# A change to a kernel

A Trainium2 kernel in raw Bass. Each change is traced through the code before it is run; then its result is given, and at the end why.

## The inputs

From the reference program:

~~~python
kernel_name = 'mk_decoder_preln_d2_seqx_r8_765c23'
~~~

The reference program's inputs, by name, type and shape:

~~~text
x: float32 [16, 64, 128]
ctx_1024: float32 [16, 64, 128]
fside_BxSx4_0: float32 [16, 64, 4]
L0_attn_Wr: float32 [1024, 128]
L0_attn_br: float32 [1024]
L0_attn_Wk: float32 [1024, 128]
L0_attn_bk: float32 [1024]
L0_attn_Wv: float32 [1024, 128]
L0_attn_bv: float32 [1024]
L0_attn_Wo: float32 [128, 1024]
L0_attn_bo: float32 [128]
L0_attn_time_decay: float32 [1024]
L0_attn_U: float32 [1024]
L0_xattn_Wq: float32 [1024, 128]
L0_xattn_bq: float32 [1024]
L0_xattn_Wk: float32 [1024, 128]
L0_xattn_bk: float32 [1024]
L0_xattn_Wv: float32 [1024, 128]
L0_xattn_bv: float32 [1024]
L0_xattn_Wo: float32 [128, 1024]
L0_xattn_bo: float32 [128]
L0_xattn_Wg: float32 [16, 8]
L0_xattn_bg: float32 [16]
L0_ffn_w_gate: float32 [384, 128]
L0_ffn_w_up: float32 [384, 128]
L0_ffn_w_down: float32 [128, 384]
L1_attn_W_qkv: float32 [128, 384]
L1_attn_b_qkv: float32 [384]
L1_xattn_Wq: float32 [128, 16, 8]
L1_xattn_Wk: float32 [128, 16, 8]
L1_xattn_Wv: float32 [128, 16, 8]
L1_xattn_Wo: float32 [16, 8, 128]
L1_ffn_rhs: float32 [128, 128]
~~~

## The kernel

This version passes the check below. Parts that the changes do not touch are left out, as marked.

~~~python
import math
from contextlib import ExitStack
import numpy as np
import concourse.bass as bass
from concourse import mybir
F32 = mybir.dt.float32
BF16 = mybir.dt.bfloat16
ALU = mybir.AluOpType
ACT = mybir.ActivationFunctionType
AX = mybir.AxisListType
P = 128
B, S, D = 16, 64, 128
TOK = B * S
HALF = TOK // 2
TILES = TOK // P
H = 16
NCH = 8
HID = 3
BLK = 32
LN_EPS = 1e-5
MAGIC = 12582912.0
QMAX16 = 32767.0
TWO_PI_HI = 6.28125
TWO_PI_LO = 2.0 * math.pi - 6.28125
PI_IN = 3.1415925
CONST_COLS = dict(ident=128, mean=128, t_rem=64, scan_mask=512, head_mask=8, half_mask=2, q_delta=16, pick=135, j_mask=8, phase=1,
                  turn=1)
PAR_COLS = dict(br=8, bk=8, bv=8, td=8, u=8, bo=1, xbq=8, xbk=8, xbv=8, xbo=1, bg=2, wg=16, abq=1, abk=1, abv=16,
                box_n=256)
def offsets(cols):
    at, found = 0, {}
    for name, n in cols.items():
        found[name] = (at, at + n)
        at += n
    return found, at
CONST_AT, CONST_N = offsets(CONST_COLS)
PAR_AT, PAR_N = offsets(PAR_COLS)
class Semaphores:
    pass
def build_program(nc, xT, ctxT, boxes, rkvo, par_in, const_in, xw_in, ffn_in, l1_in, out, g_scratch):
    with ExitStack() as ctx:
        def sb(name, shape, dt=F32):
            return ctx.enter_context(nc.sbuf_tensor(name, shape, dt))
        def sem(name):
            return ctx.enter_context(nc.semaphore(name))
        pA, pB, pC, pD = (ctx.enter_context(nc.psum_tensor(n, [P, 1024], F32)) for n in ("pA", "pB", "pC", "pD"))
        x = sb("x", [P, TOK])
        xn = sb("xn", [P, TOK])
# ... lines 49 to 54 left out
        ffn_w = sb("ffn_w", [P, 9 * P])
# ... lines 56 to 59 left out
        small = sb("small", [P, 256])
        arena_a = sb("arena_a", [P, 18752])
        arena_b = sb("arena_b", [P, 13000])
        def c(name):
            a, b = CONST_AT[name]
            return const[:, a:b]
        def p(name, i=None, n=1):
            a, b = PAR_AT[name]
            return par[:, a:b] if i is None else par[:, bass.ds(a + i, n)]
        ident, mean_w = c("ident"), c("mean")
        def carver(arena):
            at = [0]
            def carve(n):
                at[0] += n
                assert at[0] <= arena.shape[1], at[0]
                return arena[:, at[0] - n:at[0]]
            return carve
# ... lines 77 to 102 left out
        pt_x = [ca(1024).rearrange("p (c t) -> p c t", c=NCH) for _ in range(2)]
        on_x = [ca(1024) for _ in range(2)]
        ot_x = [ca(1024).rearrange("p (c t) -> p c t", c=NCH) for _ in range(2)]
        cf = carver(arena_b)
        gate = cf(HID * TOK)
        up = cf(HID * TOK)
        sig = cf(HID * TOK)
        fx = cf(TOK)
        wq_t = cf(9 * P)
        ffn_wT = cf(9 * P)
        wq_s = cf(36)
        wq_r = cf(36)
        cl = carver(arena_b)
        xb1 = [cl(P) for _ in range(2)]
        q1 = [cl(2 * P).rearrange("p (b g n) -> p b g n", b=2, g=2) for _ in range(2)]
        km1 = [cl(8 * P).rearrange("p (h t) -> p h t", h=8) for _ in range(2)]
        v1 = [[cl(H * 9).rearrange("p (c s d) -> p c s d", c=8, s=2) for _ in range(2)] for _ in range(2)]
        s1 = [cl(1024) for _ in range(2)]
        pt1 = [cl(1024).rearrange("p (c t) -> p c t", c=8) for _ in range(2)]
        on1 = [cl(P) for _ in range(2)]
        om1 = [cl(1024).rearrange("p (d j h) -> p d j h", d=8, j=8) for _ in range(2)]
        ot1 = [cl(P) for _ in range(2)]
        cq = carver(arena_a)
        xt = cq(TOK)
        xct = cq(TOK)
# ... lines 128 to 143 left out
        s.ffn_in = sem("ffn_in")
# ... lines 145 to 157 left out
        s.dve_step = sem("dve_step")
# ... lines 159 to 177 left out
        s.ln_rstd = sem("ln_rstd")
        s.ln_done = sem("ln_done")
# ... lines 180 to 213 left out
        s.s_done = sem("s_done")
        s.t_psum = sem("t_psum")
        s.pt_done = sem("pt_done")
        s.o_psum = sem("o_psum")
        s.o_inv = sem("o_inv")
        s.on_done = sem("on_done")
        s.to_psum = sem("to_psum")
        s.ot_done = sem("ot_done")
        s.wo_psum = sem("wo_psum")
        s.x2_done = sem("x2_done")
        s.ones_set = sem("ones_set")
        s.f_amax = sem("f_amax")
        s.f_tr = sem("f_tr")
        s.f_gmax = sem("f_gmax")
        s.f_bc = sem("f_bc")
        s.f_rec = sem("f_rec")
        s.f_q1 = sem("f_q1")
        s.f_q3 = sem("f_q3")
        s.w_q = sem("w_q")
        s.w_tr = sem("w_tr")
        s.w_done = sem("w_done")
        s.h_psum = sem("h_psum")
        s.h_done = sem("h_done")
        s.h_sig = sem("h_sig")
        s.h_o = sem("h_o")
        s.x3_done = sem("x3_done")
        s.xb_done = sem("xb_done")
        s.a_qk = sem("a_qk")
        s.a_q = sem("a_q")
        s.a_kd = sem("a_kd")
        s.a_vp = sem("a_vp")
# ... lines 245 to 283 left out
        def half(t, h):
            return t[:, h * HALF:(h + 1) * HALF]
        def heads(t, n=H):
            return t.rearrange("p (h k) -> p h k", h=n)
        def cols(t, n):
            return t.unsqueeze(2).to_broadcast([t.shape[0], t.shape[1], n])
        def rows(t, n):
            return t.unsqueeze(1).to_broadcast([t.shape[0], n, t.shape[1]])
        def o_place(cc):
            return (pD, 130 * cc) if cc < 3 else (pD, 512 + 130 * (cc - 3)) if cc < 6 else (pB, 512 + 130 * (cc - 6))
        block = ctx.enter_context(nc.Block())
        def run_steps(eng, step):
            step(0, 0, True, True, False, False)
            step(1, 1, True, True, True, False)
            with eng.Fori(2, TILES - 3, 2) as t:
                step(t, 0, True, True, True, True)
                step(t + 1, 1, True, True, True, True)
            step(TILES - 2, 0, True, True, True, True)
            step(TILES - 1, 1, False, True, True, True)
            step(TILES, 0, False, False, True, True)
            step(TILES + 1, 1, False, False, False, True)
        def run_tiles(eng, step):
            step(0, 0, False, True)
            with eng.Fori(1, TILES - 2, 2) as t:
                step(t, 1, True, True)
                step(t + 1, 0, True, True)
            step(TILES - 1, 1, True, False)
        def run_chunks(eng, step):
            for n in range(4):
                step(n, n // 2, n % 2, n // 2 % 2, True, n > 0, n)
            with eng.Fori(2, NCH - 1, 2) as ch:
                for j in range(4):
                    step(2 * ch + j, ch + j // 2, j % 2, j // 2 % 2, True, True, 99)
            step(2 * NCH, NCH, 0, 0, False, True, 99)
# ... lines 318 to 360 left out
        def _(pe):
            def mm(o, l, r, start=True, stop=True, **kw):
                return nc.tensor.matmul(o, l, r, start=start, stop=stop, **kw)
            def layer_norm(n, ready):
                ready()
                for h in range(2):
                    mm(half(pA, h), mean_w, half(x, h)).then_inc(s.ln_mean, 1)
                for h in range(2):
                    pe.wait_ge(s.ln_sq, 2 * n + h + 1)
                    mm(half(pB, h), mean_w, half(sq, h)).then_inc(s.ln_var, 1)
            def ready0():
                pe.wait_ge(s.x_in, 32)
                pe.wait_ge(s.const_in, 16)
# ... lines 374 to 410 left out
            pe.wait_ge(s.y_done, 2 * NCH)
            mm(half(pD, 1), w_o[1], y_sb[1], start=False, stop=False, skip_group_check=True).then_inc(s.o_acc, 1)
            layer_norm(1, lambda: pe.wait_ge(s.x1_done, 2))
            pe.wait_ge(s.xw_in, 16)
            wq, wk, wv, wo = (xw[:, 1024 * i:1024 * (i + 1)] for i in range(4))
# ... lines 416 to 418 left out
            pe.wait_ge(s.bo2_done, 1)
            pe.wait_ge(s.ln_done, 4)
            def x_q(t):
                for cc in range(NCH):
                    last = mm(pA[:, cc * P:(cc + 1) * P], wq[:, cc * P:(cc + 1) * P], xn[:, bass.ds(t * P, P)])
                last.then_inc(s.q_psum, 1)
            def x_k(t, u):
                pe.wait_ge(ctx_in[u], 8 * t + 16 - 8 * u)
                for cc in range(NCH):
                    last = mm(pC[:, cc * P:(cc + 1) * P], wk[:, cc * P:(cc + 1) * P], ctx_b[u])
                last.then_inc(s.kx_psum, 1)
            def x_v(t, u):
                pe.wait_ge(s.kx_done, 2 * t + 2)
                for sl in range(2):
                    last = mm(half(pC, sl), ctx_b[u], wv[:, 512 * sl:512 * sl + 512])
                last.then_inc(s.vx_psum, 1)
            def x_out_transposed(t, u):
                pe.wait_ge(s.on_done, t + 1)
                for cc in range(NCH):
                    last = nc.tensor.transpose(pB[:, cc * P:(cc + 1) * P], on_x[u][:, cc * P:(cc + 1) * P], ident)
                last.then_inc(s.to_psum, 1)
            def x_wo(t, u):
                pe.wait_ge(s.ot_done, t + 1)
                for cc in range(NCH):
                    last = mm(pD[:, 0:P], wo[:, cc * P:(cc + 1) * P], ot_x[u][:, cc, :], start=cc == 0, stop=cc == NCH - 1)
                last.then_inc(s.wo_psum, 1)
            def xattn(t, u, prev, nxt):
# ... lines 446 to 472 left out
                if prev:
                    pe.wait_ge(s.x2_done, t)
                for b in range(2):
                    for cc in range(NCH):
                        bank, at = o_place(cc)
                        last = mm(bank[64 * b:64 * b + 64, at:at + 130], pt_x[u][:, cc, 64 * b:64 * b + 64],
                                  v_bd[u][b][:, cc, :, :])
                last.then_inc(s.o_psum, 1)
            x_q(0)
            x_k(0, 0)
            x_v(0, 0)
            run_tiles(pe, xattn)
            x_out_transposed(TILES - 1, 1)
            x_wo(TILES - 1, 1)
            layer_norm(2, lambda: pe.wait_ge(s.x2_done, TILES))
            pe.wait_ge(s.w_q, 1)
            for j in range(9):
                dst = (pC, pD)[j // 8][:, (j % 8) * P:(j % 8 + 1) * P]
                last = nc.tensor.transpose(dst, wq_t[:, j * P:(j + 1) * P], ident)
            last.then_inc(s.w_tr, 1)
            def spread_max(n):
                pe.wait_ge(s.f_amax, n + 1)
                nc.tensor.transpose(pD[0:1, 512:640], small[:, 0:1], ident).then_inc(s.f_tr, 1)
                pe.wait_ge(s.f_gmax, n + 1)
                mm(pD[:, 640:641], ones_row, small[0:1, 1:2]).then_inc(s.f_bc, 1)
            ones_row = c("mean")[0:1, :]
            spread_max(0)
            pe.wait_ge(s.f_q3, 1)
            pe.wait_ge(s.w_done, 1)
            banks = [half(pA, 0), half(pA, 1), half(pB, 0), half(pB, 1), half(pC, 0), half(pC, 1)]
            for k in range(2):
                for j in range(2 * HID):
                    if k:
                        pe.wait_ge(s.h_done, j + 1)
                    mm(banks[j], ffn_wT[:, (k * HID + j // 2) * P:(k * HID + j // 2 + 1) * P],
                       half(fx, j % 2)).then_inc(s.h_psum, 1)
            for n in range(1, 5):
                spread_max(n)
            pe.wait_ge(s.h_o, 1)
            for h in range(2):
                for j in range(HID):
                    last = mm(half(pA, h), ffn_wT[:, (6 + j) * P:(7 + j) * P],
                              gate[:, j * TOK + h * HALF:j * TOK + (h + 1) * HALF], start=j == 0, stop=j == HID - 1)
                last.then_inc(s.h_psum, 1)
            def attention(base, cross):
                wq1, wk1, wv1 = ((l1w[:, (3 * cross + i) * P:(3 * cross + i + 1) * P]) for i in range(3))
                def project(t, u, first):
                    n = base + t
                    if cross:
                        pe.wait_ge(ctx1_in[u], 8 * t + 16 - 8 * u)
                    else:
                        pe.wait_ge(s.xb_done, t + 1)
                    if not first:
# ... lines 526 to 528 left out
                    mm(pC[:, 512:640], wq1, xn[:, bass.ds(t * P, P)])
                    mm(pC[:, 640:768], wk1, xb1[u]).then_inc(s.a_qk, 1)
                    mm(pC[:, 0:P], xb1[u], wv1).then_inc(s.a_vp, 1)
                def step(t, u, nxt, now, prev, prev2):
                    v, n = 1 - u, base + t
# ... lines 534 to 542 left out
                    if prev2 and cross:
                        pe.wait_ge(s.a_on, n - 1)
                        if not static or t >= 3:
                            pe.wait_ge(s.a_x, n - 2)
                        nc.tensor.transpose(pD[:, 0:P], on1[u], ident).then_inc(s.a_to, 1)
                    if prev:
                        pe.wait_ge(s.a_pt, 2 * n)
# ... lines 550 to 560 left out
                    if prev2 and cross:
                        pe.wait_ge(s.a_ot, t - 1)
                        mm(pD[:, P:2 * P], l1w[:, 6 * P:7 * P], ot1[u]).then_inc(s.a_wo, 1)
                    if prev2 and not cross:
                        pe.wait_ge(s.a_om, n - 1)
# ... lines 566 to 581 left out
            pe.wait_ge(s.l1_in, 16)
            layer_norm(3, lambda: pe.wait_ge(s.x3_done, 2))
            pe.wait_ge(s.ln_done, 8)
            step, project = attention(0, 0)
            project(0, 0, True)
            run_steps(pe, step)
            layer_norm(4, lambda: pe.wait_ge(s.a_x, TILES))
            pe.wait_ge(s.ln_done, 10)
            step, project = attention(TILES, 1)
            project(0, 0, False)
# ... lines 592 to 618 left out
        def _(act):
            def layer_norm(n):
                for h in range(2):
                    act.wait_ge(s.ln_xc, 2 * n + h + 1)
                    nc.scalar.activation(half(sq, h), half(xc, h), ACT.Square).then_inc(s.ln_sq, 1)
                for h in range(2):
                    act.wait_ge(s.ln_var, 2 * n + h + 1)
                    nc.scalar.activation(half(sq, h), half(pB, h), ACT.Ln, bias=eps[:]).then_inc(s.ln_ln, 1)
                    act.wait_ge(s.ln_ln, 2 * n + h + 1)
                    nc.scalar.activation(half(sq, h), half(sq, h), ACT.Exp, scale=-0.5).then_inc(s.ln_rstd, 1)
            TABLES = "natural_log_exp_and_others"
# ... lines 630 to 632 left out
            def side(t, h):
                return t[:, 2048 * h:2048 * h + 2048]
# ... lines 635 to 637 left out
            for h in range(2):
# ... lines 639 to 644 left out
                nc.scalar.activation(side(turns, h), side(feat, h), ACT.Identity, scale=100.0 / (2 * math.pi),
                                     bias=c("turn")).then_inc(s.box_t, 1)
            for h in range(2):
                act.wait_ge(s.box_cl, h + 1)
# ... lines 649 to 651 left out
            def rwkv(n, ch, h, u, front, back, n_static):
                if front:
# ... lines 654 to 656 left out
                    if n_static >= 2:
                        act.wait_ge(s.sume_done, n - 1)
                    nc.scalar.activation(e_sh[h][:, 1:HALF + 1], z_sb[h], ACT.Exp, bias=p("bk", ch)).then_inc(s.e_done, 1)
                    act.wait_ge(s.par_set, 3)
                    act.wait_ge(s.k_psum, n1)
# ... lines 662 to 666 left out
                if back:
                    act.wait_ge(s.d_done, n)
                    nc.scalar.activation(er[1 - h], er[1 - h], ACT.Ln).then_inc(s.d_log, 1)
                    act.wait_ge(s.d_log, n)
                    nc.scalar.activation(er[1 - h], er[1 - h], ACT.Exp, scale=-1.0).then_inc(s.d_inv, 1)
                if front:
                    act.wait_ge(s.par_set, 3)
# ... lines 674 to 692 left out
            def x_values(t, u):
                act.wait_ge(s.vx_psum, t + 1)
                for b in range(2):
                    for sl in range(2):
                        nc.scalar.activation(v_bd[u][b][64 * sl:64 * sl + 64, :, sl, 0:64],
                                             pC[64 * b:64 * b + 64, 512 * sl:512 * sl + 512]
                                             .rearrange("p (c d) -> p c d", c=NCH), ACT.Copy).then_inc(s.vx_done, 1)
            def x_out(t, u):
                act.wait_ge(s.to_psum, t + 1)
                nc.scalar.activation(ot_x[u].rearrange("p c t -> p (c t)"), pB[:, :], ACT.Copy).then_inc(s.ot_done, 1)
            def xattn(t, u, prev, nxt):
                if prev:
                    x_out(t - 1, 1 - u)
                act.wait_ge(s.t_psum, t + 1)
                nc.scalar.activation(pt_x[u].rearrange("p c t -> p (c t)"), pB[:, :], ACT.Exp).then_inc(s.pt_done, 1)
                if nxt:
                    if prev:
                        act.wait_ge(s.o_psum, t)
                    x_values(t + 1, 1 - u)
            x_values(0, 0)
            run_tiles(act, xattn)
            x_out(TILES - 1, 1)
            layer_norm(2)
            act.wait_ge(s.w_tr, 1)
            nc.scalar.activation(ffn_wT[:, 0:1024], pC[:, :], ACT.Copy)
            nc.scalar.activation(ffn_wT[:, 1024:1152], pD[:, 0:P], ACT.Copy).then_inc(s.w_done, 1)
            banks = [half(pA, 0), half(pA, 1), half(pB, 0), half(pB, 1), half(pC, 0), half(pC, 1)]
            for k in range(2):
                for j in range(2 * HID):
                    act.wait_ge(s.h_psum, 2 * HID * k + j + 1)
                    nc.scalar.activation((gate, up)[k][:, j * HALF:(j + 1) * HALF], banks[j], ACT.Copy)\
                        .then_inc(s.h_done, 1)
            act.wait_ge(s.f_rec, 2)
            nc.scalar.activation(gate, gate, ACT.Identity, scale=small[:, 12:13], bias=small[:, 8:9]).then_inc(s.f_q1, 1)
            act.wait_ge(s.f_q3, 2)
            nc.scalar.activation(sig, gate, ACT.Sigmoid, scale=small[:, 10:11]).then_inc(s.h_sig, 1)
            nc.scalar.preload_act_table_set(TABLES)
            act.wait_ge(s.f_rec, 3)
            nc.scalar.activation(up, up, ACT.Identity, scale=small[:, 22:23], bias=small[:, 8:9]).then_inc(s.f_q1, 1)
            act.wait_ge(s.f_rec, 4)
            nc.scalar.activation(gate, gate, ACT.Identity, scale=small[:, 32:33], bias=small[:, 8:9]).then_inc(s.f_q1, 1)
            act.wait_ge(s.f_rec, 5)
            nc.scalar.activation(gate, gate, ACT.Identity, scale=small[:, 42:43], bias=small[:, 8:9]).then_inc(s.f_q1, 1)
            def attention(base, cross):
                def values(t, u, static_n):
                    n = base + t
                    act.wait_ge(s.a_ones, 12)
                    act.wait_ge(s.a_vp, n + 1)
                    if static_n is None or static_n >= 2:
                        act.wait_ge(s.a_o, n - 1)
                    for b in range(2):
                        for sl in range(2):
                            nc.scalar.activation(v1[u][b][64 * sl:64 * sl + 64, :, sl, 0:8],
                                                 pC[64 * b:64 * b + 64, 0:P].rearrange("p (c s d) -> p c s d", c=8, s=2)
                                                 [:, :, sl, :], ACT.Copy).then_inc(s.a_v, 1)
                def step(t, u, nxt, now, prev, prev2):
                    v, n = 1 - u, base + t
                    if prev2 and cross:
                        act.wait_ge(s.a_to, n - 1)
                        nc.scalar.activation(ot1[u], pD[:, 0:P], ACT.Copy).then_inc(s.a_ot, 1)
                    if nxt:
                        values(t + 1, v, base + t + 1 if isinstance(t, int) else None)
                    if now:
                        for b in range(2):
                            act.wait_ge(s.a_tp, 2 * n + 1 + b)
                            nc.scalar.activation(pt1[u][:, 4 * b:4 * b + 4, :].rearrange("p c t -> p (c t)"), half(pB, b),
                                                 ACT.Exp).then_inc(s.a_pt, 1)
                return step, values
# ... lines 761 to 768 left out
            for h in range(2):
                act.wait_ge(s.t_x, h + 1)
                nc.scalar.activation(half(xt, h), half(pA, h), ACT.Copy).then_inc(s.t_xs, 1)
            for h in range(2):
                act.wait_ge(s.t_xc, h + 1)
                nc.scalar.activation(half(sqt, h), half(xct, h), ACT.Square).then_inc(s.t_sq, 1)
                act.wait_ge(s.t_ss, h + 1)
                st = small[:, 128 + 8 * h:132 + 8 * h]
                nc.scalar.activation(st, st, ACT.Ln, bias=eps[:], scale=1.0 / D).then_inc(s.t_ln, 1)
                act.wait_ge(s.t_ln, h + 1)
                nc.scalar.activation(st, st, ACT.Exp, scale=-0.5).then_inc(s.t_rs, 1)
            for h in range(2):
                act.wait_ge(s.t_qT, h + 1)
                nc.scalar.activation(half(q8T, h), half(pB, h).bitcast(BF16)[:, 0:HALF], ACT.Copy).then_inc(s.t_qTs, 1)
        @block.gpsimd
        def _(pool):
            g = nc.gpsimd
            g.memset(eps[:], LN_EPS)
            g.memset(small[:, 8:9], MAGIC).then_inc(s.consts_set, 1)
            g.memset(xnp[:, :, 0:1], 0.0)
            g.memset(xnp[:, :, S + 1:S + 2], 0.0)
# ... lines 790 to 795 left out
            n_wh = small_n[64:128, 0:64].rearrange("p (b o) -> p b o", b=B).unsqueeze(3).to_broadcast([64, B, 4, S])
            pool.wait_ge(s.consts_set, 2)
            pool.wait_ge(s.box_a, 1)
            pool.wait_ge(s.box_b, 1)
            g.tensor_tensor(f4[64:128], m_wh, n_wh, ALU.mult).then_inc(s.box_wh, 1)
            def rwkv(n, ch, h, u, front, back, n_static):
                if not front:
                    return
                pool.wait_ge(s.eu_clip, n + 1)
                pool.wait_ge(s.sume_done, n + 1)
                g.tensor_tensor(sum_e[h], sum_e[h], eu[h], ALU.add).then_inc(s.b_done, 1)
                pool.wait_ge(s.euv_done, n + 1)
                pool.wait_ge(s.sumev_done, n + 1)
                g.tensor_tensor(sum_ev[h], sum_ev[h], euv[h], ALU.add).then_inc(s.a_done, 1)
            run_chunks(pool, rwkv)
            pool.wait_ge(s.g_out, 16 * 16)
            for u in range(2):
                g.memset(k_bd[u].rearrange("p c s t -> p (c s t)"), 0.0).then_inc(s.ones_set, 1)
                for b in range(2):
                    g.memset(v_bd[u][b].rearrange("p c s d -> p (c s d)"), 0.0).then_inc(s.ones_set, 1)
            pool.wait_ge(s.ones_set, 6)
            for u in range(2):
                for b in range(2):
                    for sl in range(2):
                        g.memset(v_bd[u][b][64 * sl:64 * sl + 64, :, sl, 64:65], 1.0).then_inc(s.bd_zero, 1)
            pool.wait_ge(s.bd_zero, 8)
            pool.wait_ge(s.x3_done, 2)
            for u in range(2):
                for b in range(2):
                    g.memset(v1[u][b].rearrange("p c s d -> p (c s d)"), 0.0).then_inc(s.a_ones, 1)
            pool.wait_ge(s.a_ones, 4)
            for u in range(2):
                for b in range(2):
                    for sl in range(2):
                        g.memset(v1[u][b][64 * sl:64 * sl + 64, :, sl, 8:9], 1.0).then_inc(s.a_ones, 1)
            pool.wait_ge(s.a_ones, 12)
            def copy_tile(t, u, static):
                if not static or t >= 2:
                    pool.wait_ge(s.a_vp, t - 1)
                g.tensor_copy(xb1[u], xn[:, bass.ds(t * P, P)]).then_inc(s.xb_done, 1)
            def step(t, u, nxt, now, prev, prev2):
                if nxt:
                    copy_tile(t + 1, 1 - u, isinstance(t, int))
                if prev:
                    pool.wait_ge(s.a_on, t)
                    if not isinstance(t, int) or t >= 3:
                        pool.wait_ge(s.a_to, t - 2)
                    g.tensor_tensor(om1[1 - u], on1[1 - u].rearrange("p (h d) -> p d h", d=8).unsqueeze(2)
                                    .to_broadcast([P, 8, 8, H]),
                                    c("j_mask").unsqueeze(1).unsqueeze(3).to_broadcast([P, 8, 8, H]), ALU.mult)\
                        .then_inc(s.a_om, 1)
            pool.wait_ge(s.ln_done, 8)
            copy_tile(0, 0, True)
            run_steps(pool, step)
        @block.vector
        def _(dve):
            v_ = nc.vector
            linked = [0]
            def link(ins):
                linked[0] += 1
                ins.then_inc(s.dve_step, 1)
                dve.wait_ge(s.dve_step, linked[0])
            def layer_norm(n, out_of):
                for h in range(2):
                    dve.wait_ge(s.ln_mean, 2 * n + h + 1)
                    v_.tensor_tensor(half(xc, h), half(x, h), half(pA, h), ALU.subtract).then_inc(s.ln_xc, 1)
                for h in range(2):
                    dve.wait_ge(s.ln_rstd, 2 * n + h + 1)
                    o, split = out_of(h)
                    a, b = half(xc, h), half(sq, h)
                    if split:
                        a, b = (t.rearrange("p (b s) -> p b s", s=S) for t in (a, b))
                    v_.tensor_tensor(o, a, b, ALU.mult).then_inc(s.ln_done, 1)
            dve.wait_ge(s.x_in, 32)
            dve.wait_ge(s.consts_set, 2)
# ... lines 871 to 873 left out
            for h in range(2):
                dve.wait_ge(s.ln_done, h + 1)
                prev = xnp[:, 8 * h:8 * h + 8, 0:S]
                nxt = xnp[:, 8 * h:8 * h + 8, 2:S + 2]
# ... lines 878 to 913 left out
            def side(t, h):
                return t[:, 2048 * h:2048 * h + 2048]
# ... lines 916 to 941 left out
            def rwkv(n, ch, h, u, front, back, n_static):
# ... lines 943 to 956 left out
                if front:
# ... lines 958 to 969 left out
                    dve.wait_ge(s.eu_done, n + 1)
                    v_.tensor_scalar(eu[h], eu[h], math.exp(-20.0), math.exp(10.0), ALU.max, ALU.min).then_inc(s.eu_clip, 1)
                    dve.wait_ge(s.eu_clip, n + 1)
                    v_.scalar_tensor_tensor(euv[h], half(pB, h), p("bv", ch), eu[h], ALU.add, ALU.mult)\
# ... lines 974 to 983 left out
            for h in range(2):
                dve.wait_ge(s.o_acc, 2 * NCH)
                v_.tensor_scalar(half(x, h), half(pD, h), p("bo"), None, ALU.add).then_inc(s.x1_done, 1)
            dve.wait_ge(s.x1_done, 2)
            layer_norm(1, lambda h: (half(xn, h), False))
            dve.wait_ge(s.bo2_psum, 1)
            v_.tensor_scalar(der[:, 24:25], pD[:, 512:513], p("xbo"), None, ALU.add).then_inc(s.bo2_done, 1)
            dve.wait_ge(s.bo2_done, 1)
            dve.wait_ge(s.g_in, 16)
            def x_queries(t, u):
                dve.wait_ge(s.q_psum, t + 1)
                for k in range(2):
                    v_.tensor_tensor(q_x[u][:, 4 * k:4 * k + 4, :], half(pA, k).rearrange("p (c t) -> p c t", c=4),
                                     cols(p("xbq")[:, 4 * k:4 * k + 4], P), ALU.add).then_inc(s.q_done, 1)
            def x_keys(t, u):
                dve.wait_ge(s.kx_psum, t + 1)
                for sl in range(2):
                    r = slice(64 * sl, 64 * sl + 64)
                    v_.tensor_tensor(k_bd[u][r, :, sl, :], pC[r, :].rearrange("p (c t) -> p c t", c=NCH),
                                     cols(p("xbk"), P)[r], ALU.add).then_inc(s.kx_done, 1)
            def x_norm(t, u):
                dve.wait_ge(s.o_psum, t + 1)
                inv = small[:, 64:80]
                groups = ((pD, 0, 0, 3), (pD, 512, 3, 3), (pB, 512, 6, 2))
                for bank, at, c0, k in groups:
                    o = bank[:, at:at + 130 * k].rearrange("p (h d) -> p h d", d=65)
                    last = v_.reciprocal(inv[:, 2 * c0:2 * (c0 + k)].unsqueeze(2), o[:, :, 64:65])
                last.then_inc(s.o_inv, 1)
                dve.wait_ge(s.o_inv, t + 1)
                for bank, at, c0, k in groups:
                    o = bank[:, at:at + 130 * k].rearrange("p (h d) -> p h d", d=65)
                    last = v_.tensor_tensor(heads(on_x[u])[:, 2 * c0:2 * (c0 + k), :], o[:, :, 0:64],
                                            cols(inv[:, 2 * c0:2 * (c0 + k)], 64), ALU.mult)
                last.then_inc(s.on_done, 1)
            def x_residual(t):
                dve.wait_ge(s.wo_psum, t + 1)
                xs = x[:, bass.ds(t * P, P)]
                v_.scalar_tensor_tensor(xs, pD[:, 0:P], der[:, 24:25], xs, ALU.add, ALU.add).then_inc(s.x2_done, 1)
            def xattn(t, u, prev, nxt):
                if prev:
# ... lines 1024 to 1029 left out
                mx = small[:, 80:96]
                v_.tensor_reduce(mx, heads(s_x[u]), axis=AX.X, op=ALU.max).then_inc(s.s_max, 1)
                dve.wait_ge(s.s_max, t + 1)
                v_.tensor_tensor(heads(s_x[u]), heads(s_x[u]), cols(mx, S), ALU.subtract).then_inc(s.s_done, 1)
                if nxt:
                    x_keys(t + 1, 1 - u)
                if prev:
                    x_residual(t - 1)
                if nxt:
                    x_queries(t + 1, 1 - u)
            dve.wait_ge(s.bd_zero, 8)
            x_queries(0, 0)
            x_keys(0, 0)
            run_tiles(dve, xattn)
            x_norm(TILES - 1, 1)
            x_residual(TILES - 1)
            dve.wait_ge(s.ffn_in, 16)
            w3 = ffn_w[:].rearrange("p (k i) -> p k i", i=BLK)
            link(v_.tensor_reduce(wq_s, w3, axis=AX.X, op=ALU.max, apply_absolute_value=True))
            link(v_.tensor_scalar(wq_s, wq_s, 1.0 / 7.0, 1e-12, ALU.mult, ALU.max))
            link(v_.reciprocal(wq_r, wq_s))
            t3 = wq_t.rearrange("p (k i) -> p k i", i=BLK)
            link(v_.tensor_tensor(t3, w3, cols(wq_r, BLK), ALU.mult))
            link(v_.tensor_scalar(wq_t, wq_t, MAGIC, MAGIC, ALU.add, ALU.subtract))
            link(v_.tensor_scalar(wq_t, wq_t, 7.0, -8.0, ALU.min, ALU.max))
            v_.tensor_tensor(t3, t3, cols(wq_s, BLK), ALU.mult).then_inc(s.w_q, 1)
            dve.wait_ge(s.x2_done, TILES)
            layer_norm(2, lambda h: (half(xn, h), False))
            def amax(src, n):
                v_.tensor_reduce(small[:, 0:1], src, axis=AX.X, op=ALU.max, apply_absolute_value=True)\
                    .then_inc(s.f_amax, 1)
            def scale_of(n, factor, base):
                dve.wait_ge(s.f_tr, n + 1)
                v_.tensor_reduce(small[0:1, 1:2], pD[0:1, 512:640], axis=AX.X, op=ALU.max).then_inc(s.f_gmax, 1)
                dve.wait_ge(s.f_bc, n + 1)
                if factor is None:
                    link(v_.tensor_scalar(small[:, base:base + 1], pD[:, 640:641], 128.0, 1.0 / QMAX16, ALU.mult, ALU.mult))
                else:
                    link(v_.tensor_scalar(small[:, base:base + 1], pD[:, 640:641], 128.0 / QMAX16, factor, ALU.mult, ALU.mult))
                link(v_.tensor_scalar(small[:, base:base + 1], small[:, base:base + 1], 1e-12, None, ALU.max))
                link(v_.reciprocal(small[:, base + 1:base + 2], small[:, base:base + 1]))
                v_.tensor_scalar(small[:, base + 2:base + 3], small[:, base + 1:base + 2],
                                 1.0 if factor is None else factor, None, ALU.mult).then_inc(s.f_rec, 1)
                dve.wait_ge(s.f_rec, n + 1)
            def clip(dst, n):
                link(v_.tensor_scalar(dst, dst, MAGIC, QMAX16, ALU.subtract, ALU.min))
                v_.tensor_scalar(dst, dst, -QMAX16 - 1.0, None, ALU.max).then_inc(s.f_q3, 1)
            dve.wait_ge(s.ln_done, 6)
            amax(xn[:], 0)
            scale_of(0, None, 0 + 4)
            link(v_.tensor_scalar(fx, xn[:], small[:, 6:7], MAGIC, ALU.mult, ALU.add))
            clip(fx, 0)
            dve.wait_ge(s.h_done, 2 * HID)
            amax(gate, 1)
            scale_of(1, small[:, 4:5], 10)
            dve.wait_ge(s.f_q1, 1)
            clip(gate, 1)
            dve.wait_ge(s.f_q3, 2)
            dve.wait_ge(s.h_done, 4 * HID)
            amax(up, 2)
            scale_of(2, small[:, 4:5], 20)
            dve.wait_ge(s.h_sig, 1)
            link(v_.tensor_scalar(sig, sig, 65536.0, MAGIC, ALU.mult, ALU.add))
            link(v_.tensor_scalar(sig, sig, MAGIC, 65535.0, ALU.subtract, ALU.min))
            link(v_.tensor_scalar(sig, sig, 0.0, 1.0 / 65536.0, ALU.max, ALU.mult))
            link(v_.tensor_tensor(gate, gate, sig, ALU.mult))
            amax(gate, 3)
            scale_of(3, small[:, 10:11], 30)
            dve.wait_ge(s.f_q1, 2)
            clip(up, 2)
            dve.wait_ge(s.f_q1, 3)
            clip(gate, 3)
            dve.wait_ge(s.f_q3, 4)
            link(v_.tensor_scalar(small[:, 50:51], small[:, 30:31], small[:, 20:21], None, ALU.mult))
            link(v_.tensor_tensor(gate, gate, up, ALU.mult))
            amax(gate, 4)
            scale_of(4, small[:, 50:51], 40)
            dve.wait_ge(s.f_q1, 4)
            clip(gate, 4)
            dve.wait_ge(s.f_q3, 5)
            v_.tensor_scalar(gate, gate, small[:, 40:41], None, ALU.mult).then_inc(s.h_o, 1)
            for h in range(2):
                dve.wait_ge(s.h_psum, 4 * HID + h + 1)
                v_.tensor_tensor(half(x, h), half(x, h), half(pA, h), ALU.add).then_inc(s.x3_done, 1)
            dve.wait_ge(s.x3_done, 2)
            def attention(base, cross):
                def queries_keys(t, u):
                    n = base + t
                    dve.wait_ge(s.a_qk, n + 1)
                    q = pC[:, 512:640].rearrange("p (b n) -> p b n", b=2)
                    k = rows(pC[:, 640:768], 8)
                    for gg in range(2):
                        mask = c("half_mask")[:, gg:gg + 1]
                        if cross:
                            v_.tensor_scalar(q1[u][:, :, gg, :], q, 8.0 ** -0.5, mask, ALU.mult, ALU.mult).then_inc(s.a_q, 1)
                        else:
                            v_.tensor_scalar(q1[u][:, :, gg, :], q, p("abq"), mask, ALU.add, ALU.mult).then_inc(s.a_q, 1)
                    masks = cols(c("head_mask"), P)
                    if cross:
                        v_.tensor_tensor(km1[u], k, masks, ALU.mult).then_inc(s.a_kd, 1)
                    else:
                        v_.scalar_tensor_tensor(km1[u], k, p("abk"), masks, ALU.add, ALU.mult).then_inc(s.a_kd, 1)
                def step(t, u, nxt, now, prev, prev2):
                    v, n = 1 - u, base + t
                    if now:
                        for b in range(2):
                            mx = small[:, 112 + 8 * b:120 + 8 * b]
                            dve.wait_ge(s.a_s, 2 * n + 1 + b)
                            v_.tensor_reduce(mx, heads(half(pA, b), 8), axis=AX.X, op=ALU.max).then_inc(s.a_max, 1)
                            dve.wait_ge(s.a_max, 2 * n + 1 + b)
                            v_.tensor_tensor(heads(half(s1[u], b), 8), heads(half(pA, b), 8), cols(mx, S), ALU.subtract)\
                                .then_inc(s.a_sd, 1)
                    if nxt:
                        queries_keys(t + 1, v)
                    if prev:
                        dve.wait_ge(s.a_o, n)
                        if not isinstance(t, int) or t >= 3:
                            dve.wait_ge(s.a_to, n - 2) if cross else dve.wait_ge(s.a_om, n - 2)
                        o = pD[:, 512:512 + 9 * H].rearrange("p (h d) -> p h d", d=9)
                        inv = small[:, 96:112]
                        v_.reciprocal(inv.unsqueeze(2), o[:, :, 8:9]).then_inc(s.a_oinv, 1)
                        dve.wait_ge(s.a_oinv, n)
                        v_.tensor_tensor(on1[v].rearrange("p (h d) -> p h d", h=H), o[:, :, 0:8], cols(inv, 8),
                                         ALU.mult).then_inc(s.a_on, 1)
                    if prev2:
                        xs = x[:, bass.ds((t - 2) * P, P)]
                        if cross:
                            dve.wait_ge(s.a_wo, t - 1)
                            v_.tensor_tensor(xs, xs, pD[:, P:2 * P], ALU.add).then_inc(s.a_x, 1)
                        else:
                            dve.wait_ge(s.a_to, n - 1)
                            xs = xs.rearrange("p (b h o) -> p b o h", b=2, h=H)
                            v_.tensor_tensor(xs, xs, pD[:, 0:P].rearrange("p (b o h) -> p b o h", b=2, o=4),
                                             ALU.add).then_inc(s.a_x, 1)
                return step, queries_keys
# ... lines 1165 to 1169 left out
            run_steps(dve, step)
            dve.wait_ge(s.a_x, TILES)
            layer_norm(4, lambda h: (half(xn, h), False))
            step, queries_keys = attention(TILES, 1)
# ... lines 1174 to 1182 left out
            link(v_.tensor_scalar(rT, rT, small[:, 161:162], MAGIC, ALU.mult, ALU.add))
            v_.tensor_scalar(r_diag, ident, small[:, 162:163], None, ALU.mult).then_inc(s.r_dg, 1)
            link(v_.tensor_scalar(rT, rT, MAGIC, 127.0, ALU.subtract, ALU.min))
            v_.tensor_scalar(r8T[:], rT, -127.0, None, ALU.max).then_inc(s.r_q, 1)
            dve.wait_ge(s.r_qs, 1)
            dve.wait_ge(s.r_row_p, 1)
            v_.tensor_copy(r8[:], pC[:, 128:192].bitcast(BF16))
            v_.tensor_copy(r_row, pC[:, 256:384]).then_inc(s.r_row_s, 1)
            def tiles4(t, h):
                return half(t, h).rearrange("p (t d) -> p t d", d=D)
# ... lines 1193 to 1219 left out
def constants():
    q = np.arange(P)
    found = dict(
        ident=np.eye(P),
        mean=np.full((P, P), 1.0 / D),
        t_rem=np.tile(S - 1.0 - np.arange(S), (P, 1)),
        scan_mask=np.tile(np.arange(HALF) % S != 0, (P, 1)),
# ... lines 1227 to 1235 left out
def kernel(**inputs):
# ... lines 1237 to 1239 left out
    def chunked(v):
        return v.reshape(-1, P).T
# ... lines 1242 to 1247 left out
    par = dict(
# ... lines 1249 to 1255 left out
        abv=np.tile(a["L1_attn_b_qkv"][2 * P:].reshape(H, 8).T, (16, 1)),
        box_n=np.tile(boxes.reshape(B, 4, 16, 4).transpose(2, 0, 1, 3).reshape(16, 256), (8, 1)),
# ... lines 1258 to 1272 left out
    args = [nc.dram_tensor(k, v.shape, F32, kind="ExternalInput").ap() for k, v in arrays.items()]
    out = nc.dram_tensor("out", (TOK, D), F32, kind="ExternalOutput").ap()
    g_scratch = nc.dram_tensor("g_scratch", (TOK, 1024), F32, kind="Internal").ap()
# ... lines 1276 to 1279 left out
~~~

## The check

Each version is built for the chip and then run in the instruction-level simulator with its race detector on. The run must end, and the outputs must be finite and agree with the reference within bounds. A version can fail by a data race, a semaphore race, a deadlock, NaN or inf, wrong values, a read of memory that it has not written, or a refusal by the build. The simulator fills memory that was never written with NaN and refuses most reads of bytes that still belong to an earlier tile.

## Change 1, to the kernel above

~~~diff
--- before.py
+++ after.py
@@ -112,6 +112,7 @@
         ffn_wT = cf(9 * P)
         wq_s = cf(36)
         wq_r = cf(36)
+        f_diag = cf(P)
         cl = carver(arena_b)
         xb1 = [cl(P) for _ in range(2)]
         q1 = [cl(2 * P).rearrange("p (b g n) -> p b g n", b=2, g=2) for _ in range(2)]
@@ -223,12 +224,15 @@
         s.x2_done = sem("x2_done")
         s.ones_set = sem("ones_set")
         s.f_amax = sem("f_amax")
-        s.f_tr = sem("f_tr")
-        s.f_gmax = sem("f_gmax")
+        s.f_part = sem("f_part")
         s.f_bc = sem("f_bc")
         s.f_rec = sem("f_rec")
         s.f_q1 = sem("f_q1")
         s.f_q3 = sem("f_q3")
+        s.w_s = sem("w_s")
+        s.w_n = sem("w_n")
+        s.w_r = sem("w_r")
+        s.w_c = sem("w_c")
         s.w_q = sem("w_q")
         s.w_tr = sem("w_tr")
         s.w_done = sem("w_done")
@@ -482,23 +486,22 @@
             x_k(0, 0)
             x_v(0, 0)
             run_tiles(pe, xattn)
+            pe.wait_ge(s.w_q, 1)
+            for j in range(9):
+                last = nc.tensor.transpose(pC[:, j * P:(j + 1) * P] if j < 8 else pA[:, 0:P],
+                                           wq_t[:, j * P:(j + 1) * P], ident)
+            last.then_inc(s.w_tr, 1)
             x_out_transposed(TILES - 1, 1)
             x_wo(TILES - 1, 1)
-            layer_norm(2, lambda: pe.wait_ge(s.x2_done, TILES))
-            pe.wait_ge(s.w_q, 1)
-            for j in range(9):
-                dst = (pC, pD)[j // 8][:, (j % 8) * P:(j % 8 + 1) * P]
-                last = nc.tensor.transpose(dst, wq_t[:, j * P:(j + 1) * P], ident)
-            last.then_inc(s.w_tr, 1)
+            def ffn_mean():
+                pe.wait_ge(s.x2_done, TILES)
+                pe.wait_ge(s.w_done, 1)
+            layer_norm(2, ffn_mean)
             def spread_max(n):
                 pe.wait_ge(s.f_amax, n + 1)
-                nc.tensor.transpose(pD[0:1, 512:640], small[:, 0:1], ident).then_inc(s.f_tr, 1)
-                pe.wait_ge(s.f_gmax, n + 1)
-                mm(pD[:, 640:641], ones_row, small[0:1, 1:2]).then_inc(s.f_bc, 1)
-            ones_row = c("mean")[0:1, :]
+                mm(pD[:, 512:640], mean_w, f_diag).then_inc(s.f_bc, 1)
             spread_max(0)
             pe.wait_ge(s.f_q3, 1)
-            pe.wait_ge(s.w_done, 1)
             banks = [half(pA, 0), half(pA, 1), half(pB, 0), half(pB, 1), half(pC, 0), half(pC, 1)]
             for k in range(2):
                 for j in range(2 * HID):
@@ -506,10 +509,12 @@
                         pe.wait_ge(s.h_done, j + 1)
                     mm(banks[j], ffn_wT[:, (k * HID + j // 2) * P:(k * HID + j // 2 + 1) * P],
                        half(fx, j % 2)).then_inc(s.h_psum, 1)
-            for n in range(1, 5):
+                    if k and j == 2:
+                        spread_max(1)
+            for n in range(2, 5):
                 spread_max(n)
-            pe.wait_ge(s.h_o, 1)
-            for h in range(2):
+            for h in range(2):
+                pe.wait_ge(s.h_o, h + 1)
                 for j in range(HID):
                     last = mm(half(pA, h), ffn_wT[:, (6 + j) * P:(7 + j) * P],
                               gate[:, j * TOK + h * HALF:j * TOK + (h + 1) * HALF], start=j == 0, stop=j == HID - 1)
@@ -711,28 +716,23 @@
                     x_values(t + 1, 1 - u)
             x_values(0, 0)
             run_tiles(act, xattn)
+            act.wait_ge(s.w_tr, 1)
+            nc.scalar.activation(ffn_wT[:, 0:1024], pC[:, :], ACT.Copy)
+            nc.scalar.activation(ffn_wT[:, 1024:1152], pA[:, 0:P], ACT.Copy).then_inc(s.w_done, 1)
             x_out(TILES - 1, 1)
             layer_norm(2)
-            act.wait_ge(s.w_tr, 1)
-            nc.scalar.activation(ffn_wT[:, 0:1024], pC[:, :], ACT.Copy)
-            nc.scalar.activation(ffn_wT[:, 1024:1152], pD[:, 0:P], ACT.Copy).then_inc(s.w_done, 1)
+            nc.scalar.preload_act_table_set("sigmoid_and_others")
             banks = [half(pA, 0), half(pA, 1), half(pB, 0), half(pB, 1), half(pC, 0), half(pC, 1)]
             for k in range(2):
                 for j in range(2 * HID):
                     act.wait_ge(s.h_psum, 2 * HID * k + j + 1)
                     nc.scalar.activation((gate, up)[k][:, j * HALF:(j + 1) * HALF], banks[j], ACT.Copy)\
                         .then_inc(s.h_done, 1)
-            act.wait_ge(s.f_rec, 2)
-            nc.scalar.activation(gate, gate, ACT.Identity, scale=small[:, 12:13], bias=small[:, 8:9]).then_inc(s.f_q1, 1)
             act.wait_ge(s.f_q3, 2)
-            nc.scalar.activation(sig, gate, ACT.Sigmoid, scale=small[:, 10:11]).then_inc(s.h_sig, 1)
+            for i in range(2):
+                nc.scalar.activation(sig[:, 1536 * i:1536 * i + 1536], gate[:, 1536 * i:1536 * i + 1536], ACT.Sigmoid,
+                                     scale=small[:, 10:11]).then_inc(s.h_sig, 1)
             nc.scalar.preload_act_table_set(TABLES)
-            act.wait_ge(s.f_rec, 3)
-            nc.scalar.activation(up, up, ACT.Identity, scale=small[:, 22:23], bias=small[:, 8:9]).then_inc(s.f_q1, 1)
-            act.wait_ge(s.f_rec, 4)
-            nc.scalar.activation(gate, gate, ACT.Identity, scale=small[:, 32:33], bias=small[:, 8:9]).then_inc(s.f_q1, 1)
-            act.wait_ge(s.f_rec, 5)
-            nc.scalar.activation(gate, gate, ACT.Identity, scale=small[:, 42:43], bias=small[:, 8:9]).then_inc(s.f_q1, 1)
             def attention(base, cross):
                 def values(t, u, static_n):
                     n = base + t
@@ -819,6 +819,16 @@
                     for sl in range(2):
                         g.memset(v_bd[u][b][64 * sl:64 * sl + 64, :, sl, 64:65], 1.0).then_inc(s.bd_zero, 1)
             pool.wait_ge(s.bd_zero, 8)
+            w3 = ffn_w[:].rearrange("p (k i) -> p k i", i=BLK)
+            t3 = wq_t.rearrange("p (k i) -> p k i", i=BLK)
+            pool.wait_ge(s.w_s, 1)
+            g.tensor_tensor(t3, w3, cols(wq_r, BLK), ALU.mult).then_inc(s.w_n, 1)
+            pool.wait_ge(s.w_n, 1)
+            g.tensor_scalar(wq_t, wq_t, MAGIC, MAGIC, ALU.add, ALU.subtract).then_inc(s.w_r, 1)
+            pool.wait_ge(s.w_r, 1)
+            g.tensor_scalar(wq_t, wq_t, 7.0, -8.0, ALU.min, ALU.max).then_inc(s.w_c, 1)
+            pool.wait_ge(s.w_c, 1)
+            g.tensor_tensor(t3, t3, cols(wq_s, BLK), ALU.mult).then_inc(s.w_q, 1)
             pool.wait_ge(s.x3_done, 2)
             for u in range(2):
                 for b in range(2):
@@ -1040,74 +1050,72 @@
             dve.wait_ge(s.bd_zero, 8)
             x_queries(0, 0)
             x_keys(0, 0)
+            dve.wait_ge(s.ffn_in, 16)
+            link(v_.tensor_reduce(wq_s, ffn_w[:].rearrange("p (k i) -> p k i", i=BLK), axis=AX.X, op=ALU.max,
+                                  apply_absolute_value=True))
+            link(v_.tensor_scalar(wq_s, wq_s, 1.0 / 7.0, 1e-12, ALU.mult, ALU.max))
+            v_.reciprocal(wq_r, wq_s).then_inc(s.w_s, 1)
             run_tiles(dve, xattn)
             x_norm(TILES - 1, 1)
             x_residual(TILES - 1)
-            dve.wait_ge(s.ffn_in, 16)
-            w3 = ffn_w[:].rearrange("p (k i) -> p k i", i=BLK)
-            link(v_.tensor_reduce(wq_s, w3, axis=AX.X, op=ALU.max, apply_absolute_value=True))
-            link(v_.tensor_scalar(wq_s, wq_s, 1.0 / 7.0, 1e-12, ALU.mult, ALU.max))
-            link(v_.reciprocal(wq_r, wq_s))
-            t3 = wq_t.rearrange("p (k i) -> p k i", i=BLK)
-            link(v_.tensor_tensor(t3, w3, cols(wq_r, BLK), ALU.mult))
-            link(v_.tensor_scalar(wq_t, wq_t, MAGIC, MAGIC, ALU.add, ALU.subtract))
-            link(v_.tensor_scalar(wq_t, wq_t, 7.0, -8.0, ALU.min, ALU.max))
-            v_.tensor_tensor(t3, t3, cols(wq_s, BLK), ALU.mult).then_inc(s.w_q, 1)
             dve.wait_ge(s.x2_done, TILES)
             layer_norm(2, lambda h: (half(xn, h), False))
-            def amax(src, n):
-                v_.tensor_reduce(small[:, 0:1], src, axis=AX.X, op=ALU.max, apply_absolute_value=True)\
-                    .then_inc(s.f_amax, 1)
-            def scale_of(n, factor, base):
-                dve.wait_ge(s.f_tr, n + 1)
-                v_.tensor_reduce(small[0:1, 1:2], pD[0:1, 512:640], axis=AX.X, op=ALU.max).then_inc(s.f_gmax, 1)
+            def amax(src, column=0):
+                return v_.tensor_reduce(small[:, column:column + 1], src, axis=AX.X, op=ALU.max, apply_absolute_value=True)
+            def scale_of(n, parts, factor, base):
+                if parts > 1:
+                    link(v_.tensor_reduce(small[:, 0:1], small[:, 0:parts], axis=AX.X, op=ALU.max))
+                v_.tensor_scalar(f_diag, ident, small[:, 0:1], None, ALU.mult).then_inc(s.f_amax, 1)
                 dve.wait_ge(s.f_bc, n + 1)
+                sc, inv, use = (small[:, base + i:base + i + 1] for i in range(3))
+                link(v_.tensor_reduce(inv, pD[:, 512:640], axis=AX.X, op=ALU.max))
                 if factor is None:
-                    link(v_.tensor_scalar(small[:, base:base + 1], pD[:, 640:641], 128.0, 1.0 / QMAX16, ALU.mult, ALU.mult))
+                    link(v_.tensor_scalar(sc, inv, 128.0 / QMAX16, 1e-12, ALU.mult, ALU.max))
+                    v_.reciprocal(use, sc).then_inc(s.f_rec, 1)
                 else:
-                    link(v_.tensor_scalar(small[:, base:base + 1], pD[:, 640:641], 128.0 / QMAX16, factor, ALU.mult, ALU.mult))
-                link(v_.tensor_scalar(small[:, base:base + 1], small[:, base:base + 1], 1e-12, None, ALU.max))
-                link(v_.reciprocal(small[:, base + 1:base + 2], small[:, base:base + 1]))
-                v_.tensor_scalar(small[:, base + 2:base + 3], small[:, base + 1:base + 2],
-                                 1.0 if factor is None else factor, None, ALU.mult).then_inc(s.f_rec, 1)
+                    link(v_.tensor_scalar(sc, inv, 128.0 / QMAX16, factor, ALU.mult, ALU.mult))
+                    link(v_.tensor_scalar(sc, sc, 1e-12, None, ALU.max))
+                    link(v_.reciprocal(inv, sc))
+                    v_.tensor_scalar(use, inv, factor, None, ALU.mult).then_inc(s.f_rec, 1)
                 dve.wait_ge(s.f_rec, n + 1)
-            def clip(dst, n):
-                link(v_.tensor_scalar(dst, dst, MAGIC, QMAX16, ALU.subtract, ALU.min))
-                v_.tensor_scalar(dst, dst, -QMAX16 - 1.0, None, ALU.max).then_inc(s.f_q3, 1)
-            dve.wait_ge(s.ln_done, 6)
-            amax(xn[:], 0)
-            scale_of(0, None, 0 + 4)
-            link(v_.tensor_scalar(fx, xn[:], small[:, 6:7], MAGIC, ALU.mult, ALU.add))
-            clip(fx, 0)
-            dve.wait_ge(s.h_done, 2 * HID)
-            amax(gate, 1)
-            scale_of(1, small[:, 4:5], 10)
-            dve.wait_ge(s.f_q1, 1)
-            clip(gate, 1)
+                return sc, use
+            link(amax(xn[:]))
+            s_x16, use = scale_of(0, 1, None, 4)
+            for h in range(2):
+                link(v_.tensor_scalar(half(fx, h), half(xn, h), use, MAGIC, ALU.mult, ALU.add))
+            v_.tensor_scalar(fx, fx, MAGIC, None, ALU.subtract).then_inc(s.f_q3, 1)
+            def piece_maxima(src, done):
+                for j in range(2 * HID):
+                    dve.wait_ge(s.h_done, done + j + 1)
+                    last = amax(src[:, j * HALF:(j + 1) * HALF], j)
+                link(last)
+            piece_maxima(gate, 0)
+            s_gate, use = scale_of(1, 2 * HID, s_x16, 10)
+            link(v_.tensor_scalar(gate, gate, use, MAGIC, ALU.mult, ALU.add))
+            v_.tensor_scalar(gate, gate, MAGIC, None, ALU.subtract).then_inc(s.f_q3, 1)
+            piece_maxima(up, 2 * HID)
+            s_up, use = scale_of(2, 2 * HID, s_x16, 20)
+            link(v_.tensor_scalar(up, up, use, MAGIC, ALU.mult, ALU.add))
+            link(v_.tensor_scalar(up, up, MAGIC, None, ALU.subtract))
             dve.wait_ge(s.f_q3, 2)
-            dve.wait_ge(s.h_done, 4 * HID)
-            amax(up, 2)
-            scale_of(2, small[:, 4:5], 20)
-            dve.wait_ge(s.h_sig, 1)
-            link(v_.tensor_scalar(sig, sig, 65536.0, MAGIC, ALU.mult, ALU.add))
-            link(v_.tensor_scalar(sig, sig, MAGIC, 65535.0, ALU.subtract, ALU.min))
-            link(v_.tensor_scalar(sig, sig, 0.0, 1.0 / 65536.0, ALU.max, ALU.mult))
-            link(v_.tensor_tensor(gate, gate, sig, ALU.mult))
-            amax(gate, 3)
-            scale_of(3, small[:, 10:11], 30)
-            dve.wait_ge(s.f_q1, 2)
-            clip(up, 2)
-            dve.wait_ge(s.f_q1, 3)
-            clip(gate, 3)
-            dve.wait_ge(s.f_q3, 4)
-            link(v_.tensor_scalar(small[:, 50:51], small[:, 30:31], small[:, 20:21], None, ALU.mult))
-            link(v_.tensor_tensor(gate, gate, up, ALU.mult))
-            amax(gate, 4)
-            scale_of(4, small[:, 50:51], 40)
-            dve.wait_ge(s.f_q1, 4)
-            clip(gate, 4)
-            dve.wait_ge(s.f_q3, 5)
-            v_.tensor_scalar(gate, gate, small[:, 40:41], None, ALU.mult).then_inc(s.h_o, 1)
+            for i in range(2):
+                a, b = (t[:, 1536 * i:1536 * i + 1536] for t in (sig, gate))
+                dve.wait_ge(s.h_sig, i + 1)
+                link(v_.tensor_scalar(a, a, 65536.0, MAGIC, ALU.mult, ALU.add))
+                link(v_.tensor_scalar(a, a, MAGIC, 65535.0, ALU.subtract, ALU.min))
+                link(v_.scalar_tensor_tensor(b, a, 1.0 / 65536.0, b, ALU.mult, ALU.mult))
+                link(amax(b, i))
+            s_gate2, use = scale_of(3, 2, s_gate, 30)
+            link(v_.tensor_scalar(gate, gate, use, MAGIC, ALU.mult, ALU.add))
+            link(v_.tensor_scalar(small[:, 50:51], s_gate2, s_up, None, ALU.mult))
+            link(v_.scalar_tensor_tensor(gate, gate, MAGIC, up, ALU.subtract, ALU.mult))
+            link(amax(gate))
+            s_o, use = scale_of(4, 1, small[:, 50:51], 40)
+            g3 = gate.rearrange("p (j t) -> p j t", j=HID)
+            for h in range(2):
+                o = g3[:, :, h * HALF:(h + 1) * HALF]
+                link(v_.tensor_scalar(o, o, use, MAGIC, ALU.mult, ALU.add))
+                v_.tensor_scalar(o, o, MAGIC, s_o, ALU.subtract, ALU.mult).then_inc(s.h_o, 1)
             for h in range(2):
                 dve.wait_ge(s.h_psum, 4 * HID + h + 1)
                 v_.tensor_tensor(half(x, h), half(x, h), half(pA, h), ALU.add).then_inc(s.x3_done, 1)
~~~

### Trace

1. Hunks in order.
- Carve: `f_diag = cf(P)` is added at the end of the FFN carve of `arena_b`.
- Semaphores: `f_tr` and `f_gmax` go. `f_part`, `w_s`, `w_n`, `w_r` and `w_c` arrive.
- PE: the nine weight transposes move ahead of `x_out_transposed(7)`, into `pC` and `pA[:, 0:P]`. `layer_norm(2)` gains a `w_done` wait. `spread_max` becomes one matmul into `pD[:, 512:640]`. `spread_max(1)` sits inside the k=1 loop. `h_o` is waited per half.
- ACT: the weight copies move before `x_out(7)`, a sigmoid preload is added, the four Identity steps go, and the sigmoid is split in two.
- Pool: it takes four weight-quantisation operations.
- DVE: the weight scales come before `run_tiles`. `amax`, `scale_of` and the FFN chain are rewritten over columns of `small`.

2. Space and placement. `gate`, `up` and `sig` take 3072 columns each, giving 9216. `fx` ends at 10240, `wq_t` at 11392, `ffn_wT` at 12544, `wq_s` at 12580, `wq_r` at 12616 and `f_diag` at 12744. The carver's assertion limit is 13000. The L1 carve `cl` sums to 256+512+2048+576+2048+2048+256+2048+256 = 10048, so it stays below `wq_t`.

3. Does the early write of `wq_t`, `wq_s` and `wq_r` hit live cross-attention data? The visible cross-attention buffers come from `ca`, whose parent arena is in a left-out line, as is anything else living in `arena_b` at that time. DVE first waits `bd_zero` 8, which follows the pool's `g_out` 256, and it has already passed `o_acc` 2*NCH. No printed line shows an overlap. The issue point of the `ffn_in` DMA is also left out.

4. Weight chain. DVE: `tensor_reduce` linked, `tensor_scalar` linked, `reciprocal(...)` increments `w_s`. Pool: waits `w_s` 1, then multiplies with `w_n`, rounds with `w_r`, clips with `w_c`, and multiplies with `w_q`. Each pool operation waits for the one before, which is what the Trainium skill's GPSIMD page asks for when a dependent read might cross cores. All operands are SBUF, so the no-PSUM rule for GpSimd holds. PE waits `w_q` 1 before reading `wq_t`.

5. PSUM of the moved transposes. `pC` was last written by `x_v(7)` and read by ACT's `x_values(7)`. PE's matmul of tile 7 reads `v_bd`, but its wait lines in `xattn` are left out, as are those for `pA`. After the transposes, ACT copies and increments `w_done`. `ffn_mean` waits for that before `pA` is overwritten, and the FFN matmuls into `pC` come later still. The removed `w_done` wait before the FFN matmuls is thus covered.

6. Could the new order deadlock? PE waits `w_q`, which pool reaches from `w_s` alone. ACT waits `w_tr` before `x_out(7)`. PE then waits `on_done` 8 from DVE's `x_norm(7)`, which needs only `o_psum` 8. `spread_max(1)` waits `f_amax` 2. DVE gets there after `h_done` 6, and ACT supplies six from the k=0 matmuls already issued. For k=1, j=0..2 waits `h_done` 1..3. No cycle appears.

7. Spread maths. `mm(pD[:, 512:640], mean_w, f_diag)` gives out[m, n] = small[n, 0]/128 on every partition. The row maximum times `128.0 / QMAX16` is the global maximum over 32767. `f_diag` is rewritten only after `f_bc` n+1 has been waited for, so its reader has finished.

8. Columns of `small`, with numbers. `s_x16, use = scale_of(0, 1, None, 4)` runs `sc, inv, use = (small[:, base + i:base + i + 1] for i in range(3))`, so `s_x16` is column 4, `inv` column 5 and `use` column 6. Column 8 holds MAGIC. The new maxima are written by `last = amax(src[:, j * HALF:(j + 1) * HALF], j)` for `j in range(2 * HID)`, which is columns 0, 1, 2, 3, 4, 5.

9. Does any maximum land on a live scale? Trip j=0 writes column 0, and j=3 writes column 3. Trip j=4 writes `small[:, 4:5]`, which is `s_x16`. Its next read is `scale_of(1, 2 * HID, s_x16, 10)`, where `factor` is that access pattern: `v_.tensor_scalar(sc, inv, 128.0 / QMAX16, factor, ALU.mult, ALU.mult)`. Nothing copies column 4 elsewhere between. The reader therefore gets each partition's maximum of `gate` piece 4 instead of the activation scale. Column 5 is scratch by then, and column 6 is not touched.

10. What follows from it. `use` is `factor / sc`, so the factor nearly cancels and the integers in `gate` stay sound. Column 10, `s_gate`, does not cancel. A correct `s_x16` is a small number, a few units over 32767. A maximum of the integer products is of order 1e4 or more. Sigmoid's `scale=small[:, 10:11]` is then larger by a factor near 1e8, so it saturates to about 0 or 1. `piece_maxima(up, 2 * HID)` overwrites column 4 again before `scale_of(2, ..., s_x16, 20)`, so `s_up` is wrong too. `small[:, 50:51]` multiplies both errors, and `s_o` scales the FFN output by them.

11. Is it a race or a non-finite value first? The scale write and the maxima are all on DVE, with `link` or `f_rec` waits between, so the overwrite is ordered. For magnitude, two scales near 1e4 to 1e5 times integer products near 1e8 give about 1e16 to 1e18. Squared in `layer_norm(3)` that is 1e32 to 1e36, below fp32's limit for ordinary weights though not by a wide margin at the top. Finite is the likelier result.

12. Remaining places. The reduction of `small[:, 0:parts]` into column 0 has a linked writer. ACT's sigmoid waits `f_q3` 2, after `f_rec` 2. Gate halves are multiplied only after `h_sig` i+1. `h_o` is incremented once per half, each before PE reads that half. `preload_act_table_set(TABLES)` restores the Exp and Ln set before the L1 work.

13. Weighing. The overwrite of column 4 happens on every schedule and feeds the gate, up and output scales. The left-out lines leave only possible faults. The forecast is finite but wrong outputs, with overflow to inf in the squared residual as the second possibility.

Verdict before the run: it gives wrong values (chance of passing: 3 in 100).

### Result

The version failed with a data race.

~~~text
RaceCondition: Single-core race (core 0)
READ(xn) without proper synchronization with prior op WRITE(xn) which is DVE instruction #359, but this READ is only synchronized with DVE instructions through #358.
Prior Instruction I-2844 : DVE TensorTensor wait:S[ln_rstd]>=5 out=[dt.float32@xn_set:[[1024, 128], [1, 512]]] in=[dt.float32@xc_set:[[1024, 128], [1, 512]], dt.float32@sq_set:[[1024, 128], [1, 512]]] op=AluOpType.mult  update:S[ln_done]++1
Current Instruction I-2847 : DVE TensorReduce out=[dt.float32@small_set:[[256, 128], [1, 1]]] in=[dt.float32@xn_set:[[1024, 128], [1, 1024]]] op=AluOpType.max axis=AxisListType.X apply_absolute_value=True  update:S[dve_step]++1
~~~

## Trying a fix

The prior write, DVE #359, waits for `ln_rstd` 5, so it is the half h=0 of `layer_norm(2)` writing `xn` and raising `ln_done`. The reader I-2847 is `link(amax(xn[:]))`, over all 1024 columns, and it is synchronized only through #358. The change deleted `dve.wait_ge(s.ln_done, 6)`, and program order on one engine does not make the data visible. A repair needs both halves' completion before the reduction: four earlier increments plus two give 6. Restoring the wait there also covers both reads of `xn` for `fx`. Separately, step 9's overwrite stands: maxima fill columns 0 to 5, while `s_x16` lives in column 4. Base 16 uses columns 16 to 18, clear of the maxima, MAGIC in 8 and the bases 10, 20, 30 and 40.

~~~diff
--- before.py
+++ after.py
@@ -1080,6 +1080,7 @@
                 dve.wait_ge(s.f_rec, n + 1)
                 return sc, use
+            dve.wait_ge(s.ln_done, 6)
             link(amax(xn[:]))
-            s_x16, use = scale_of(0, 1, None, 4)
+            s_x16, use = scale_of(0, 1, None, 16)
             for h in range(2):
                 link(v_.tensor_scalar(half(fx, h), half(xn, h), use, MAGIC, ALU.mult, ALU.add))
~~~

The count 6 is reached by `layer_norm(2)` itself, so the wait closes the race without a deadlock. With base 16 the activation scale survives both calls of `piece_maxima`, and the gate, up and output scales come out right. No printed line uses columns 16 to 18. The risk left is a fault the race hid, likely in the early use of `arena_b` or in `pA` and `pC` behind left-out waits. A pass is the likelier outcome. Chance of passing: 85 in 100.

The patched version passed the check.

The patched version passed, so the race on `xn` is closed and no further failure shows in the simulator; it was not run on a chip. The restored wait cures the fault and gives up no part of the change, because the reduction over all of `xn` needs both halves. The move to base 16 follows from the printed columns, but no run tested it apart from the wait.

## Why change 1 failed

By the Trainium skill's VectorE page, the DRAIN between VectorE instructions does not make a read after a write safe. The kernel before the change waited for both halves. `link` orders only what follows its own instruction.

The page's stale tail was measured with reader directly behind writer; one intervening operation removes it. The second-half write directly precedes this reduction, while the reported first-half pair has that write between. Whether a chip would use stale columns in the maximum is not run.

The trace in hindsight. Step 1 omitted the removal of `dve.wait_ge(s.ln_done, 6)`, and no later step visited the join between `layer_norm(2, lambda h: (half(xn, h), False))` and `link(amax(xn[:]))`. Step 11 asked whether a race comes first, but it checked only the scale write and the maxima of column 4 and took DVE order as settled by `link` and `f_rec`, without asking what precedes the first linked instruction.

Step 13 ranked column 4 as the first failure, but the unsynchronised read of `xn` also occurs on every schedule and comes earlier.

The overwrite in steps 8 to 10 does follow from the printed lines. Its effect in the failing version is not run, because the race stops it, and the patched version no longer contains it.

To carry over. When a rewrite of a VectorE chain deletes a semaphore wait before a reader, find each earlier write of those bytes, VectorE's own writes included, and the wait that still covers it; a helper that waits after its own instruction does not order that instruction's inputs.
